# A change to a kernel

A Trainium2 kernel in raw Bass. Each change is traced through the code before it is run; then its result is given, and at the end why.

## The inputs

From the reference program:

~~~python
kernel_name = 'mk_seq_postln_d2_jaxref_r4_9a4b2d'
~~~

The reference program's inputs, by name, type and shape:

~~~text
L0_attn_x: float32 [2, 2048, 256]
L0_attn_rms1_w: float32 [256]
L0_attn_rms2_w: float32 [256]
L0_attn_in_proj_w: float32 [1024, 256]
L0_attn_conv_w: float32 [512, 4]
L0_attn_conv_b: float32 [512]
L0_attn_x_proj_w: float32 [48, 512]
L0_attn_dt_proj_w: float32 [512, 16]
L0_attn_dt_proj_b: float32 [512]
L0_attn_A_log: float32 [512, 16]
L0_attn_D_skip: float32 [512]
L0_attn_out_proj_w: float32 [256, 512]
L0_attn_fc1_w: float32 [512, 256]
L0_attn_fc1_b: float32 [512]
L0_attn_fc2_w: float32 [512, 512]
L0_attn_fc2_b: float32 [512]
L0_attn_fc3_w: float32 [256, 512]
L0_attn_fc3_b: float32 [256]
L0_ffn_Wr: float32 [256, 8]
L0_ffn_Wg: float32 [8, 256, 128]
L0_ffn_Wu: float32 [8, 256, 128]
L0_ffn_Wd: float32 [8, 128, 256]
L0_ffn_Sg: float32 [256, 256]
L0_ffn_Su: float32 [256, 256]
L0_ffn_Sd: float32 [256, 256]
L0_ffn_expert_bias: float32 [8]
L1_attn_Wq: float32 [256, 256]
L1_attn_Wk: float32 [256, 256]
L1_attn_Wv: float32 [256, 256]
L1_attn_Wo: float32 [256, 256]
L1_ffn_ln_g: float32 [256]
L1_ffn_ln_b: float32 [256]
L1_ffn_w_qkv_l: float32 [256, 1536]
L1_ffn_w_out_l: float32 [512, 256]
L1_ffn_null_q: float32 [256]
L1_ffn_rt_q: float32 [1, 256]
L1_ffn_rt_kv: float32 [1, 256]
L1_ffn_rms_g: float32 [256]
L1_ffn_w_q_h: float32 [256, 512]
L1_ffn_w_kv_h: float32 [256, 8, 128]
L1_ffn_null_kv: float32 [2, 8, 64]
L1_ffn_w_out_h: float32 [512, 256]
~~~

## The kernel

This version passes the check below. Parts that the changes do not touch are left out, as marked.

~~~python
import math
from contextlib import ExitStack
import concourse.bass as bass
from concourse import mybir
F32 = mybir.dt.float32
BF16 = mybir.dt.bfloat16
F32R = mybir.dt.float32r
I32 = mybir.dt.int32
U32 = mybir.dt.uint32
ALU = mybir.AluOpType
ACT = mybir.ActivationFunctionType
AXX = mybir.AxisListType.X
P = 128
D = 256
DH = D // P
BATCH, SEQ = 2, 2048
# ... lines 17 to 357 left out
        def since(eng, sem, count):
            if count > 0:
                eng.wait_ge(S[sem], count)
# ... lines 361 to 1135 left out
                    for mm in range(2):
                        drives(2 * (Q * i + q) + mm)
                    for mm in range(2):
                        if mm == 1 and Q * i + q + 1 < Q * GROUPS:
                            bs_came(Q * i + q + 1)
                        scans(2 * (Q * i + q) + mm)
                        if (q, mm) == (1, 1) and one:
                            gate(i - 1, 1)
                        if (q, mm) == (3, 1) and i == LAST:
                            statistic(i - 2, 0)
                        if (q, mm) == (5, 1) and two and i < LAST:
                            statistic(i - 2, 0)
                        if (q, mm) == (7, 0) and i == LAST:
                            statistic(i - 2, 1)
                        if (q, mm) == (10, 1) and two and i < LAST:
                            statistic(i - 2, 1)
                        if (q, mm) == (19, 1):
                            gate(i, 0)
                        if (q, mm) == (21, 1) and two and i < LAST:
                            statistic(i - 2, 2)
                        if (q, mm) == (23, 0) and i == LAST:
                            statistic(i - 2, 2)
                        if (q, mm) == (23, 1) and i == LAST:
                            statistic(i - 2, 3)
                        if (q, mm) == (23, 1) and two and i < LAST:
                            statistic(i - 2, 3)
                        if (q, mm) == (24, 0) and i == LAST:
                            variances(i - 2)
                        if (q, mm) == (26, 0) and two and i < LAST:
                            variances(i - 2)
                        if (q, mm) == (29, 0) and i == LAST:
                            statistic(i - 1, 0)
                        if (q, mm) == (30, 0) and i == LAST:
                            statistic(i - 1, 1)
                        if (q, mm) == (30, 0) and i == LAST:
                            statistic(i - 1, 2)
                        if (q, mm) == (31, 0) and i == LAST:
                            statistic(i - 1, 3)
                        if (q, mm) == (31, 1) and i == LAST:
                            variances(i - 1)
            def first_dt(m):
                dve.wait_ge(S["first_w"], m + 1)
                v.scalar_tensor_tensor(out=ex[:, m, :], in0=ln[:, m, :], scalar=neg_one[:, :], in1=ex[:, m, :], op0=ALU.add, op1=ALU.subtract)\
                 .then_inc(S["first_rest"] if m == 0 else S["rest_done"], 1)
                dve.wait_ge(S["first_log"], m + 1)
                dve.wait_ge(S["first_rest"] if m == 0 else S["rest_done"], 1)
                v.scalar_tensor_tensor(out=ln[:, m, :], in0=dt[:, m, :], scalar=ln_one[:, :], in1=ex[:, m, :], op0=ALU.add, op1=ALU.subtract)\
                 .then_inc(S["first_log_full"] if m == 0 else S["log_full"], 1)
                dve.wait_ge(S["dt_abs"], m + 1)
                dve.wait_ge(S["first_log_full"] if m == 0 else S["log_full"], 1)
                v.tensor_tensor(out=dt[:, m, :], in0=ramp[:, m, :], in1=ln[:, m, :], op=ALU.add).then_inc(S["first_dt"] if m == 0 else S["dt_done"], 1)
                dve.wait_ge(S["first_dt"] if m == 0 else S["dt_done"], 1)
                v.tensor_tensor(out=weight[m][:, :], in0=dt[:, m, :], in1=u[:, m, :], op=ALU.mult).then_inc(S["w_moved"], 1)
            dve.wait_ge(S["made"], MADE)
            dve.wait_ge(S["w_first"], FIRST)
            for m in range(MB):
                for k in range(CONV):
                    v.tensor_scalar(tap_of(m, k), K["ident"][:, :], conv_w[:, m, k:k + 1], None, ALU.mult).then_inc(S["taps_made"], 1)
            for m in range(MB):
                v.tensor_scalar(diag_skip[:, m, :], K["ident"][:, :], skip[:, m:m + 1], None, ALU.mult).then_inc(S["diags"], 1)
            for m in ON_DVE:
                for k in range(CONV - 1):
                    first_tap(m, k)
            dve.wait_ge(S["ln_one"], 1)
            first_dt(0)
            first_dt(1)
            bs_came(0)
            for i in range(GROUPS):
                body(i)
            gate(LAST, 1)
E = 8
FE = 128
FS = 256
UNITS = FS // P
SUNITS = GROUPS * UNITS
FRONT_GROUPS = 3
FRONT = UNITS * FRONT_GROUPS
NT = SEQ // P
NB = 2 * NT + E - 1
PAIRS_OF = -(-NB // 2)
ALL_PAIRS = BATCH * PAIRS_OF
LCH = 8
CHUNKS_OF = 2 * NT // LCH
XRING, ERING, CRING = 16, 3, 8
MOMENTS, NORMALS = {8: 3, 11: 4, 13: 5, 15: 6}, {10: 3, 13: 4, 14: 5, 15: 6}
ROOTS = (5, 9, 13, 20, 25, 29)
COLLECTED = {10: (16, 17), 11: (18, 19, 20), 12: (21, 22, 23), 13: (24, 25), 14: (26, 27), 15: (28, 29, 30, 31)}
LATE = 27
def front_extras(u, at):
    return {(2, 0): ("xT", 4, 0), (2, 1): ("xT", 4, 1), (2, 2): ("xT", 5, 0), (3, 0): ("lg", 4, 0), (3, 1): ("xT", 5, 1), (3, 2): ("lg", 5, 0),
            (4, 0): ("xT", 6, 0), (4, 1): ("xT", 6, 1), (4, 2): ("lg", 6, 0), (5, 0): ("xT", 7, 0), (5, 1): ("xT", 7, 1), (5, 2): ("lg", 7, 0)}.get((u, at))
def back_extras(u):
    return {9: (("sx", 0, 0), ("sx", 0, 1)), 10: (("sq", 0, 0), ("sq", 0, 1)), 11: (("sk", 0, 0), ("sk", 0, 1)),
            SUNITS - 1: tuple(("sv", 0, a) for a in range(GT))}.get(u, ())
def blocks_of(q):
    return min(2, NB - 2 * (q % PAIRS_OF))
FIRST_UNITS = (("xT", 0, 0), ("xT", 0, 1), ("xT", 1, 0), ("xT", 1, 1))
OPENING_UNITS = FIRST_UNITS + (("lg", 0, 0), ("xT", 2, 0), ("xT", 2, 1), ("lg", 1, 0),
                               ("xT", 3, 0), ("xT", 3, 1), ("lg", 2, 0), ("lg", 3, 0))
def moe_turns():
    order = [(unit, k % 2) for k, unit in enumerate(OPENING_UNITS)]
    order += [(front_extras(u, at), 1) for u in range(FRONT) for at in range(3) if front_extras(u, at)]
    order += [((kind, b, 0), 0) for b in range(BATCH) for kind in ("cnt", "list")]
    order += [(unit, k % 2) for k, unit in enumerate(unit for u in range(FRONT, SUNITS) for unit in back_extras(u))]
    found = {}
    for bank in range(2):
        mine = [unit for unit, at in order if at == bank]
        for turn, unit in enumerate(mine):
            found[unit] = (bank, turn, mine[turn - 1] if turn else None)
    return found
def moe_emptied(kind, i, k):
    return {"xT": ("xT_full", DH * i + k + 1), "lg": ("logit_out", i + 1), "cnt": ("cnt_used", i + 1), "list": ("lists_full", i + 1),
            "sx": ("sx_full", k + 1), "sq": ("sq_low", k + 1), "sk": ("sk_low", k + 1), "sv": ("sv_full", k + 1)}[kind]
def moe_phase(nc, X, K, Wr, Wg, Wu, Wd, Sg, Su, Sd, expert_bias):
    K["experts"] = (Wr, Wg, Wu, Wd, Sg, Su, Sd, expert_bias)
def experts_block(nc, X, K, I, T):
    Wr, Wg, Wu, Wd, Sg, Su, Sd, expert_bias = K["experts"]
    with ExitStack() as ctx:
        A = Alloc(nc, ctx, "moe")
        flat = lambda a: a[:, :, :].rearrange("p m q -> p (m q)")
        halves = lambda a: a.rearrange("p (h t) -> p h t", h=DH)
        wr, ebias = A.sb("wr", [P, DH, E]), A.sb("ebias", [P, E])
        ws, sd = A.sb("ws", [P, UNITS, 2, DH, P]), A.sb("sd", [P, UNITS, D])
        table = T["V"][:, :, :, :].rearrange("p n h d -> p (n h d)")
        EW = E * 2 * FE
        gu_in = table[:, 0:DH * EW].rearrange("p (h e c f) -> p h e c f", h=DH, e=E, c=2)
        dn_in = table[:, DH * EW:DH * EW + E * D].rearrange("p (e d) -> p e d", e=E)
        later = K["wqkv"][:, :, :].rearrange("p h e -> p (h e)")
        silu, prod = ([later[:, (2 * n + k) * GN:(2 * n + k + 1) * GN] for k in range(2)] for n in range(2))
        xT = [T["qh"], T["ql"], T["kh"], A.sb("xT3", [P, DH, GN]), T["xT"], A.sb("xT5", [P, DH, GN]), A.sb("xT6", [P, DH, GN]), halves(later[:, 4 * GN:6 * GN])]
        xrow = [nc.dram_tensor(f"token_rows{b}", (SEQ, D), F32).ap() for b in range(BATCH)]
        erow = [nc.dram_tensor(f"expert_rows{b}", (NB * P, D), F32).ap() for b in range(BATCH)]
        wide = T["wide"]
        x_ring = [wide[:, k * 2 * D:(k + 1) * 2 * D].bitcast(F32).rearrange("p (b d) -> p b d", b=2) for k in range(XRING)]
        c_ring = [wide[:, (XRING + k) * 2 * D:(XRING + k + 1) * 2 * D].bitcast(F32).rearrange("p (s d) -> p s d", s=2) for k in range(CRING)]
        xbT = [flat(T["qh"])[:, k * GN:(k + 1) * GN].rearrange("p (b h r) -> p b h r", b=2, h=DH) for k in range(2)]
        sil, hid = ([flat(T["ql"])[:, (2 * n + k) * D:(2 * n + k + 1) * D].rearrange("p (b f) -> p b f", b=2) for k in range(2)] for n in range(2))
        hT = [flat(T["kl"])[:, k * D:(k + 1) * D].rearrange("p (b r) -> p b r", b=2) for k in range(2)]
        eo = [flat(T["kh"])[:, 0:GN], flat(T["kh"])[:, GN:2 * GN], flat(T["kl"])[:, GN:2 * GN]]
        hot_r = [flat(T[n]).bitcast(BF16).rearrange("p (j r) -> p j r", j=LCH) for n in ("wq", "wk")]
        vb = [flat(T[n]).bitcast(BF16)[:, 0:LCH * NB * 2].rearrange("p (j k c) -> p j k c", j=LCH, c=2) for n in ("wv", "wo")]
        hot_b = A.sb("hot_b", [P, LCH, NB], BF16)
        before, ones = A.sb("before", [P, P], BF16), A.sb("all", [P, P], BF16)
        rank, go_on = A.sb("rank", [P, NT, E]), A.sb("go_on", [P, E, NT])
        iota_r, iota_b, steps, one8 = A.sb("iota_r", [P, P]), A.sb("iota_b", [P, NB]), A.sb("steps", [P, NT]), A.sb("one8", [P, E])
        ptok, ttok = A.sb("ptok", [P, 1]), A.sb("ttok", [P, NT])
        lg, eq, key, first, second = (A.sb(n, [P, NT, E]) for n in ("lg", "eq", "key", "first", "second"))
        both, incl, pos, over_n = A.sb("both", [P, E, NT], BF16), A.sb("incl", [P, E, NT]), A.sb("pos", [P, E, NT]), A.sb("over_n", [P, E, NT])
        m1, m2, km, th = (A.sb(n, [P, NT]) for n in ("m1", "m2", "km", "th"))
        nb, upto, base = (A.sb(n, [P, E]) for n in ("nb", "upto", "base"))
        past, expert = A.sb("past", [1, NB, E]), A.sb("expert", [1, NB])
        posf, rf, bf = (A.sb(n, [P, 2, NT]) for n in ("posf", "rf", "bf"))
        ru, bu = (A.sb(n, [P, 2, NT], U32) for n in ("ru", "bu"))
        p1, p2 = ([A.sb(f"{n}_{b}", [P, NT]) for b in range(BATCH)] for n in ("p1", "p2"))
        posu = [A.sb(f"posu{b}", [P, 2, NT], U32) for b in range(BATCH)]
        listu = [A.sb(f"listu{b}", [P, NB], U32) for b in range(BATCH)]
        etab = [A.sb(f"etab{b}", [1, NB], U32) for b in range(BATCH)]
        stat = [A.sb(f"stat{k}", [P, GT, 6]) for k in range(2)]
        mv, rstd = ([A.sb(f"{n}{k}", shape) for k in range(2)] for n, shape in (("mv", [P, GT, 2]), ("rstd", [P, GT])))
        pg, pu, po = ([A.ps(f"{n}{k}") for k in range(2)] for n in ("pg", "pu", "po"))
        bank = [A.ps(f"bank{k}") for k in range(2)]
        ph = bank[1]
        S = {n: A.sem(n) for n in (
            "thin_in", "shared_in", "gu_in", "dn_in", "spill0", "spill1", "consts", "xT_full", "logit_out", "route", "gap", "tanh", "weights", "both_full",
            "cnt_used", "hot_full", "listed", "lists_full", "etab_full", "gated", "upped", "silued", "prod_done", "downed", "x_added",
            "xb_turned", "xb_copied", "gu_done", "sil_done", "h_done", "h_turned", "hT_full", "eo_done", "eo_copied",
            "mix", "combined", "late_var", "late_root", "late_done", "var_done", "rstd_done", "x_done", "made", "ones", "ones_in", "next_in",
            "sx_full", "sq_high", "sq_low", "sk_high", "sk_low", "sv_full")}
        placed = [A.sem(f"placed{s}") for s in range(2)]
        bank_full = [A.sem(f"bank{k}_full") for k in range(2)]
        xg_in = [A.sem(f"xg_in{k}") for k in range(XRING)]
        cg_in = [A.sem(f"cg_in{k}") for k in range(CRING)]
        eo_out = [A.sem(f"eo_out{k}") for k in range(ERING)]
        TURN = moe_turns()
        block = ctx.enter_context(nc.Block())
        CONSTS, MADE = 13, 2
        LAST_FRONT = ("lg", GROUPS - 1, 0)
        def since(eng, sem, count):
            if count > 0:
                eng.wait_ge(S[sem], count)
        def stored(eng, pairs):
            for k in range(ERING):
                if len(range(k, pairs, ERING)):
                    eng.wait_ge(eo_out[k], 16 * len(range(k, pairs, ERING)))
        @block.sync
        def _(sp):
            sp.dma_start(wr[:, :, :], Wr.rearrange("(h p) e -> p h e", p=P)).then_inc(S["thin_in"], 16)
            sp.dma_start(ebias[:, :], expert_bias.unsqueeze(0).to_broadcast([P, E])).then_inc(S["thin_in"], 16)
            for n in range(UNITS):
                for c, src in enumerate((Sg, Su)):
                    sp.dma_start(ws[:, n, c, :, :], src[n]).then_inc(S["shared_in"], 16)
            sp.dma_start(sd[:, :, :], Sd.rearrange("(n p) d -> p n d", p=P)).then_inc(S["shared_in"], 16)
            sp.dma_start(xrow[0].rearrange("(t p) d -> p t d", p=P), X[:, 0:NT, :]).then_inc(S["spill0"], 16)
            for h in range(DH):
                for c, src in enumerate((Wg, Wu)):
                    sp.dma_start(gu_in[:, h, :, c, :], src[:, h, :, :]).then_inc(S["gu_in"], 16)
            sp.dma_start(dn_in, Wd.rearrange("e f d -> f e d")).then_inc(S["dn_in"], 16)
            sp.wait_ge(S["late_done"], GT)
            sp.dma_start(xrow[1].rearrange("(t p) d -> p t d", p=P), X[:, NT:2 * NT, :]).then_inc(S["spill1"], 16)
            for q in range(ALL_PAIRS):
                b, k = divmod(q, PAIRS_OF)
                if q == PAIRS_OF:
                    sp.wait_ge(S["lists_full"], BATCH)
                    for n in "qkvo":
                        sp.dma_start(T["w" + n][:, :, :], I["L1_attn_W" + n].rearrange("(h p) e -> p h e", p=P)).then_inc(S["next_in"], 16)
                sp.wait_ge(S["eo_copied"], q + 1)
                n = blocks_of(q)
                sp.dma_start(erow[b][2 * k * P:(2 * k + n) * P, :].rearrange("(c p) d -> p c d", p=P),
                             eo[q % ERING][:, 0:n * D].rearrange("p (c d) -> p c d", c=n)).then_inc(eo_out[q % ERING], 16)
            sp.wait_ge(S["sq_low"], DH)
            for k, (at, src) in enumerate(((0, T["qh"]), (SD, T["qh"]), (2 * SD, T["ql"]))):
                for s in range(2):
                    if k:
                        sp.wait_ge(placed[s], 16 * k)
                    sp.dma_start(T["QP0"][64 * s + at:64 * s + at + SD, :, :].bitcast(F32), src[:, s, :]).then_inc(placed[s], 16)
            sp.wait_ge(S["sk_low"], DH)
            sp.wait_ge(S["ones"], 1)
            sp.wait_ge(S["xb_turned"], ALL_PAIRS)
            for s in range(2):
                for half in range(2):
                    at = 64 * s + SROWS - 1
                    sp.dma_start(T["KP"][at:at + 1, :, half * GN:(half + 1) * GN].bitcast(F32), table[0:SH // 2, 6 * GN:7 * GN])\
                      .then_inc(S["ones_in"], 16)
            for k, (at, src) in enumerate(((0, T["kh"]), (SD, T["kl"]), (2 * SD, T["kh"]))):
                for s in range(2):
                    sp.wait_ge(placed[s], 16 * (3 + k))
                    sp.dma_start(T["KP"][64 * s + at:64 * s + at + SD, :, 0:GN].bitcast(F32), src[:, s, :]).then_inc(placed[s], 16)
            sp.wait_ge(S["thin_in"], 32)
            sp.wait_ge(S["shared_in"], 80)
            sp.wait_ge(S["gu_in"], 64)
            sp.wait_ge(S["dn_in"], 16)
            sp.wait_ge(S["spill0"], 16)
            sp.wait_ge(S["spill1"], 16)
            sp.wait_ge(S["next_in"], 64)
            sp.wait_ge(S["ones_in"], 64)
            stored(sp, ALL_PAIRS)
            for s in range(2):
                sp.wait_ge(placed[s], 96)
        @block.gpsimd
        def _(pool):
            g = nc.gpsimd
            ready = Steps(pool, S["consts"])
            ready.then(g.iota(rank[:, :, :], pattern=[[0, NT], [-1, E]], base=E, channel_multiplier=0, allow_small_or_imprecise_dtypes=True))
            ready.then(g.memset(before[:, :], 1.0))
            ready.then(g.memset(ones[:, :], 1.0))
            ready.then(g.memset(one8[:, :], 1.0))
            ready.then(g.iota(iota_r[:, :], pattern=[[1, P]], base=0, channel_multiplier=0, allow_small_or_imprecise_dtypes=True))
            ready.then(g.iota(iota_b[:, :], pattern=[[1, NB]], base=0, channel_multiplier=0, allow_small_or_imprecise_dtypes=True))
            ready.then(g.iota(steps[:, :], pattern=[[P, NT]], base=0, channel_multiplier=0, allow_small_or_imprecise_dtypes=True))
            ready.then(g.iota(ttok[:, :], pattern=[[P, NT]], base=0, channel_multiplier=0, allow_small_or_imprecise_dtypes=True))
            ready.then(g.iota(ptok[:, :], pattern=[[0, 1]], base=0, channel_multiplier=1, allow_small_or_imprecise_dtypes=True))
            ready.then(g.memset(go_on[:, :, :], 1.0))
            ready.chain(g.memset(T["band"][:, :], 0.0))
            ready.then(g.memset(go_on[:, :, 0], 0.0))
            ready.chain(g.affine_select(out=before[:, :], in_=before[:, :], compare_op=ALU.is_gt, fill=0.0, base=0, pattern=[[1, P]],
                                        channel_multiplier=-1))
            ready.chain(g.affine_select(out=T["band"][:, :], in_=T["band"][:, :], compare_op=ALU.is_ge, fill=-BIG, base=-1,
                                        pattern=[[1, KEYS]], channel_multiplier=-1))
            ready.then(g.affine_select(out=T["band"][:, :], in_=T["band"][:, :], compare_op=ALU.is_ge, fill=-BIG, base=P,
                                       pattern=[[-1, KEYS]], channel_multiplier=1))
            pool.wait_ge(S["late_var"], 1)
            g.tensor_tensor(out=rstd[1][:, :], in0=mv[1][:, :, 1], in1=K["neghalf"][:, 0:GT], op=ALU.pow).then_inc(S["late_root"], 1)
            def fetch(q):
                b, k = divmod(q, PAIRS_OF)
                if k == 0:
                    pool.wait_ge(S["lists_full"], b + 1)
                    pool.wait_ge(S[f"spill{b}"], 16)
                since(pool, "xb_turned", q - XRING + 1)
                for c in range(blocks_of(q)):
                    at = bass.IndirectOffsetOnAxis(ap=listu[b][:, 2 * k + c:2 * k + c + 1], axis=0)
                    g.indirect_dma_start(out=x_ring[q % XRING][:, c, :], out_offset=None, in_=xrow[b], in_offset=at).then_inc(xg_in[q % XRING], 16)
            def collect(m):
                b, t = divmod(m, NT)
                if t == 0:
                    stored(pool, (b + 1) * PAIRS_OF)
                since(pool, "combined", m - CRING + 1)
                for s in range(2):
                    at = bass.IndirectOffsetOnAxis(ap=posu[b][:, s, t:t + 1], axis=0)
                    g.indirect_dma_start(out=c_ring[m % CRING][:, s, :], out_offset=None, in_=erow[b], in_offset=at).then_inc(cg_in[m % CRING], 16)
            def root(j):
                pool.wait_ge(S["var_done"], j + 1)
                since(pool, "x_done", GT * (j - 1))
                g.tensor_tensor(out=rstd[j % 2][:, :], in0=mv[j % 2][:, :, 1], in1=K["neghalf"][:, 0:GT], op=ALU.pow).then_inc(S["rstd_done"], 1)
            ahead = ALL_PAIRS - 4
            for q in range(ahead):
                fetch(q)
            for m in range(TILES):
                collect(m)
                if m < ALL_PAIRS - ahead:
                    fetch(ahead + m)
                if m in ROOTS:
                    root(ROOTS.index(m))
            for j in range(len(ROOTS), GROUPS - 1):
                root(j)
        @block.tensor
        def _(pe):
            t = nc.tensor
            def take(*unit):
                b, turn_, before_ = TURN[unit]
                if before_:
                    name, count_ = moe_emptied(*before_)
                    pe.wait_ge(S[name], count_)
                return bank[b]
            def fill(ins, *unit):
                ins.then_inc(bank_full[TURN[unit][0]], 1)
            def extra(kind, i, k):
                to = take(kind, i, k)
                if kind == "xT":
                    if i == GROUPS - 1:
                        pe.wait_ge(S["late_done"], GT)
                    for a in range(GT):
                        ins = t.transpose(to[:, a * P:(a + 1) * P], X[:, i * GT + a, k * P:(k + 1) * P], K["ident"][:, :])
                if kind == "lg":
                    pe.wait_ge(S["xT_full"], DH * (i + 1))
                    for a in range(GT):
                        for hh in range(DH):
                            ins = t.matmul(to[:, a * E:(a + 1) * E], xT[i][:, hh, a * P:(a + 1) * P], wr[:, hh, :],
                                           start=(hh == 0), stop=(hh == DH - 1))
                if kind == "cnt":
                    pe.wait_ge(S["both_full"], i + 1)
                    pe.wait_ge(S["consts"], CONSTS)
                    counted = both[:, :, :].rearrange("p e t -> p (e t)")
                    t.matmul(to[:, 0:P], before[:, :], counted, start=True, stop=True)
                    ins = t.matmul(to[:, P:2 * P], ones[:, :], counted, start=True, stop=True)
                if kind == "sx":
                    if k == 0:
                        pe.wait_ge(S["hT_full"], ALL_PAIRS)
                        pe.wait_ge(S["x_done"], GT)
                    for a in range(GT):
                        ins = t.transpose(to[:, a * P:(a + 1) * P], X[:, a, k * P:(k + 1) * P], K["ident"][:, :])
                if kind in ("sq", "sk"):
                    pe.wait_ge(S["next_in"], 64)
                    pe.wait_ge(S["sx_full"], DH)
                    w_ = T["wq" if kind == "sq" else "wk"]
                    for hh in range(DH):
                        ins = t.matmul(to[:, :], w_[:, hh, k * P:(k + 1) * P], T["xT"][:, hh, :], start=(hh == 0), stop=(hh == DH - 1))
                if kind == "sv":
                    for hh in range(DH):
                        ins = t.matmul(to[:, 0:D], T["xT"][:, hh, k * P:(k + 1) * P], T["wv"][:, hh, :], start=(hh == 0), stop=(hh == DH - 1))
                fill(ins, kind, i, k)
            def list_chunk(b, c):
                if c == 0:
                    take("list", b, 0)
                pe.wait_ge(S["hot_full"], CHUNKS_OF * b + c + 1)
                for j in range(LCH):
                    ins = t.matmul(bank[0][:, 0:2 * NB], hot_r[c % 2][:, j, :], vb[c % 2][:, j, :, :].rearrange("p k c -> p (k c)"),
                                   start=(c == 0 and j == 0), stop=(c == CHUNKS_OF - 1 and j == LCH - 1))
                if c < CHUNKS_OF - 1:
                    ins.then_inc(S["listed"], 1)
                else:
                    fill(ins, "list", b, 0)
            def gate(u):
                g_, n = divmod(u, UNITS)
                if u == 0:
                    pe.wait_ge(S["shared_in"], 80)
                if n == 0:
                    pe.wait_ge(S["xT_full"], DH * (g_ + 1))
                since(pe, "silued", u - 1)
                if u == FRONT:
# ... lines 1495 to 1517 left out
            def turn_rows(q):
                pe.wait_ge(xg_in[q % XRING], 16 * sum(blocks_of(k) for k in range(q % XRING, q + 1, XRING)))
# ... lines 1520 to 1522 left out
                for c in range(blocks_of(q)):
                    for hh in range(DH):
                        at = (DH * c + hh) * P
                        ins = t.transpose(pg[q % 2][:, at:at + P], x_ring[q % XRING][:, c, hh * P:(hh + 1) * P], K["ident"][:, :])
                ins.then_inc(S["xb_turned"], 1)
            where = {}
            def look_up(q):
                b, k = divmod(q, PAIRS_OF)
# ... lines 1531 to 1629 left out
        def _(act):
# ... lines 1631 to 1646 left out
            def rows_turned(q):
                act.wait_ge(S["xb_turned"], q + 1)
# ... lines 1649 to 1661 left out
            def out_rows(q):
# ... lines 1663 to 1665 left out
                if q >= ERING:
                    act.wait_ge(eo_out[q % ERING], 16 * (q // ERING))
                n = blocks_of(q)
                a_.activation(eo[q % ERING][:, 0:n * D], po[q % 2][:, 0:n * D], ACT.Copy).then_inc(S["eo_copied"], 1)
# ... lines 1670 to 1710 left out
        def _(dve):
            v = nc.vector
            st, mix = Steps(dve, S["route"]), Steps(dve, S["mix"])
            added, mixed = Steps(dve, S["x_added"]), Steps(dve, S["combined"])
# ... lines 1715 to 1745 left out
            def route_places(b):
# ... lines 1747 to 1749 left out
                st.then(v.tensor_tensor(out=over_n[:, :, :], in0=over(incl[:, :, NT - 1], NT), in1=each(steps[:, :], E), op=ALU.is_gt))
# ... lines 1751 to 1757 left out
                st.chain(v.scalar_tensor_tensor(out=pos[:, :, :], in0=over(base[:, :], NT), scalar=float(P), in1=pos[:, :, :],
# ... lines 1759 to 1771 left out
            def list_chunk(b, c):
                s, lo = divmod(c * LCH, NT)
# ... lines 1774 to 1825 left out
            def adds(g_):
                dve.wait_ge(S[f"spill{g_ * GT // NT}"], 16)
                for half in range(2):
                    some = slice(g_ * GT + 2 * half, g_ * GT + 2 * half + 2)
                    dve.wait_ge(S["downed"], 2 * g_ + half + 1)
                    if g_ >= FRONT_GROUPS:
                        since(dve, "combined", mixed.n)
# ... lines 1833 to 1846 left out
            def combine(m):
                b, t_ = divmod(m, NT)
                dve.wait_ge(cg_in[m % CRING], 32 * (m // CRING + 1))
# ... lines 1850 to 1852 left out
                mix.chain(v.scalar_tensor_tensor(out=X[:, m, :], in0=c_ring[m % CRING][:, 0, :], scalar=p1[b][:, t_:t_ + 1], in1=X[:, m, :],
                                                 op0=ALU.mult, op1=ALU.add))
                v.scalar_tensor_tensor(out=X[:, m, :], in0=c_ring[m % CRING][:, 1, :], scalar=p2[b][:, t_:t_ + 1], in1=X[:, m, :],
                                       op0=ALU.mult, op1=ALU.add).then_inc(S["combined"], 1)
                mixed.n += 1
            def moments(j):
                dve.wait_ge(S["combined"], GT * (j + 1))
# ... lines 1860 to 1872 left out
            def collected(m):
                combine(m)
                if m % GT == GT - 1 and m < NT - 1:
# ... lines 1876 to 1922 left out
            for q in range(ALL_PAIRS + 2):
# ... lines 1924 to 1931 left out
                if 0 <= q - LATE < NT:
                    collected(q - LATE)
            for m in range(ALL_PAIRS + 2 - LATE, NT):
# ... lines 1935 to 2001 left out
def sliding_phase(nc, X, K, I):
# ... lines 2003 to 2005 left out
    with ExitStack() as ctx:
        A = Alloc(nc, ctx, "both")
        T = {n: A.sb(n, [P, DH, GN]) for n in ("xT", "qh", "ql", "kh", "kl")}
# ... lines 2009 to 2011 left out
        T["QP0"], wide = A.sb("QP0", [P, SH // 2, GN], F32R), A.sb("wide", [P, KEYS_ + 2 * QUERIES], F32R)
        T["wide"] = wide[:, :]
        T["KP"] = wide[:, 0:KEYS_].rearrange("p (i t) -> p i t", i=SH // 2)
        for k in range(1, QR):
            T[f"QP{k}"] = wide[:, KEYS_ + (k - 1) * QUERIES:KEYS_ + k * QUERIES].rearrange("p (i t) -> p i t", i=SH // 2)
# ... lines 2017 to 2052 left out
        def since(eng, sem, count):
            if count > 0:
                eng.wait_ge(S[sem], count)
# ... lines 2056 to 2507 left out
def light_phase(nc, X, K, I, R, out):
    T = BT
    with ExitStack() as ctx:
# ... lines 2511 to 2533 left out
        ones, before = A.sb("ones", [P, P]), A.sb("before", [P, P])
# ... lines 2535 to 2611 left out
        wide = lambda a: over(a[:, :], T)
# ... lines 2613 to 2620 left out
        def since(eng, sem, count):
            if count > 0:
                eng.wait_ge(S[sem], count)
# ... lines 2624 to 3325 left out
        def _(dve):
# ... lines 3327 to 3404 left out
            def route_move(i):
# ... lines 3406 to 3410 left out
                st.then(tt(out=d[:, :, :], in0=s[:, :, :], in1=wide(na), op=ALU.min))
                st.chain(v.tensor_scalar(mlow[:, :], na[:, :], 0.0, None, ALU.min))
                tt(out=d[:, :, :], in0=d[:, :, :], in1=wide(mlow), op=ALU.subtract).then_inc(S["moved"], 1)
# ... lines 3414 to 3418 left out
            def route_keys():
                st.chain(tt(out=s[:, :, :], in0=s[:, :, :], in1=wide(na), op=ALU.subtract))
# ... lines 3421 to 3438 left out
            def route_flags():
                st.chain(tt(out=lt[:, :, :], in0=key[:, :, :], in1=wide(cut), op=ALU.is_lt))
                st.chain(v.tensor_reduce(part[:, :], lt[:, :, :], AXX, ALU.add))
                tt(out=eq[:, :, :], in0=key[:, :, :], in1=wide(cut), op=ALU.is_equal).then_inc(S["flagged"], 1)
# ... lines 3443 to 3747 left out
~~~

## The check

Each version is built for the chip and then run in the instruction-level simulator with its race detector on. The run must end, and the outputs must be finite and agree with the reference within bounds. A version can fail by a data race, a semaphore race, a deadlock, NaN or inf, wrong values, a read of memory that it has not written, or a refusal by the build. The simulator fills memory that was never written with NaN and refuses most reads of bytes that still belong to an earlier tile.

## Change 1, to the kernel above

~~~diff
--- before.py
+++ after.py
@@ -1216,7 +1216,7 @@
 ALL_PAIRS = BATCH * PAIRS_OF
 LCH = 8
 CHUNKS_OF = 2 * NT // LCH
-XRING, ERING, CRING = 16, 3, 8
+XRING, ERING, CRING, CFROM = 4, 3, 8, 16
 MOMENTS, NORMALS = {8: 3, 11: 4, 13: 5, 15: 6}, {10: 3, 13: 4, 14: 5, 15: 6}
 ROOTS = (5, 9, 13, 20, 25, 29)
 COLLECTED = {10: (16, 17), 11: (18, 19, 20), 12: (21, 22, 23), 13: (24, 25), 14: (26, 27), 15: (28, 29, 30, 31)}
@@ -1267,7 +1267,7 @@
         erow = [nc.dram_tensor(f"expert_rows{b}", (NB * P, D), F32).ap() for b in range(BATCH)]
         wide = T["wide"]
         x_ring = [wide[:, k * 2 * D:(k + 1) * 2 * D].bitcast(F32).rearrange("p (b d) -> p b d", b=2) for k in range(XRING)]
-        c_ring = [wide[:, (XRING + k) * 2 * D:(XRING + k + 1) * 2 * D].bitcast(F32).rearrange("p (s d) -> p s d", s=2) for k in range(CRING)]
+        c_ring = [wide[:, (CFROM + k) * 2 * D:(CFROM + k + 1) * 2 * D].bitcast(F32).rearrange("p (s d) -> p s d", s=2) for k in range(CRING)]
         xbT = [flat(T["qh"])[:, k * GN:(k + 1) * GN].rearrange("p (b h r) -> p b h r", b=2, h=DH) for k in range(2)]
         sil, hid = ([flat(T["ql"])[:, (2 * n + k) * D:(2 * n + k + 1) * D].rearrange("p (b f) -> p b f", b=2) for k in range(2)] for n in range(2))
         hT = [flat(T["kl"])[:, k * D:(k + 1) * D].rearrange("p (b r) -> p b r", b=2) for k in range(2)]
~~~

### Trace

1. The diff, in order.
 - Hunk 1: `XRING` goes 16 to 4, and `CFROM = 16` is new. It touches `x_ring`, the `xg_in` semaphores, the slot index `q % XRING` and the wait in `fetch`.
 - Hunk 2: `c_ring` starts at `CFROM + k` instead of `XRING + k`, inside `wide`.

2. Addresses. `c_ring[k]` covers columns (16+k)*512 to (17+k)*512 of `wide`, so slots 0..7 span 8192..12288. Before the change `XRING` was 16, so the bytes are the same. `x_ring` now covers 0..2048 and nothing overlaps. `CFROM` is defined beside `XRING` before use. No bounds question is left.

3. Counts. `NT` = 2048/128 = 16, `NB` = 2*16+8-1 = 39, `PAIRS_OF` = 20, `ALL_PAIRS` = 40. `blocks_of(q)` is 2, except 1 for q = 19 and 39. `ahead` = 36.

4. Do the `xg_in` totals survive four slots? `fetch` increments `xg_in[q % XRING]` by 16 per block. `turn_rows` waits for `16 * sum(blocks_of(k) for k in range(q % XRING, q + 1, XRING))`.
 - q = 0: 32. q = 4: slot 0, 64.
 - q = 19: slot 3, pairs 3, 7, 11, 15, 19, giving 16*9 = 144.
 - q = 39: slot 3, ten pairs, two of them single, giving 16*18 = 288.
 The fetch side produces the same totals.

5. Can two fetches of one slot be in flight together? `since(pool, "xb_turned", q - XRING + 1)` gives for q = 4 a wait for 1, which means pair 0 has been turned. That turn itself waited for the slot's full count, so DMA increments of two generations never mix. The transposes have also finished reading before the slot is overwritten: the increment sits on the last transpose, and matmuls complete in order on that engine. Both race suspicions are closed by this wait.

6. What does the shorter ring do to Pool's program order? The loop is `for q in range(ahead): fetch(q)`, then `collect(m)`, then `fetch(ahead + m)`. The last fetch before any collect is q = 35.
 - Before: it waits for `xb_turned` >= 35-16+1 = 20.
 - After: it waits for 35-4+1 = 32, so pair 31 must be turned before `collect(0)` is issued.

7. Who needs `collect(0)`? The Vector queue runs `for q in range(ALL_PAIRS + 2)` with `if 0 <= q - LATE < NT: collected(q - LATE)`, and `LATE` is 27. In its trip 27 it calls `combine(0)`, whose `dve.wait_ge(cg_in[m % CRING], 32 * (m // CRING + 1))` is a wait for 32 on `cg_in[0]`. Only `collect(0)` supplies that. Vector's later trips stay behind this wait, since its queue is FIFO.

8. Can the tensor queue turn pair 31 while Vector is parked in trip 27?
 - `turn_rows(31)` writes `pg[1]`.
 - The staging for rows and hidden values is two deep: `pg`, `pu`, `po`, `xbT`, `sil`, `hid`, `hT`.
 - Vector's two extra trips suggest stages up to two pairs behind the loop index, so by trip 27 it has served roughly pair 27 or an earlier one.
 - Pair 31 is four beyond that.
 The bodies of Vector's trips and of the tensor loop are left out, so the exact lead is not printed. A lead of four would have to run through two-slot buffers, in a tensor program that interleaves later stages of earlier pairs.

9. A middle trip checks the early part. `fetch(20)` waits for `lists_full` >= 2, `spill1` and `xb_turned` >= 17. Vector has no combine before trip 27, so pairs up to the high twenties flow. `fetch(30)` waits for 27 turned and `fetch(31)` for 28, which are reachable. `fetch(35)` needs 32 and is the tight one.

10. Does the old ring confirm where the slack lay? With 16 slots, `fetch(35)` needed 20 turned, long met by trip 27. `collect(0)` then needed only `stored(pool, 20)`, the 20 pairs of batch 0. `fetch(36)` follows `collect(0)` and needed 21. With 4 slots it needs 33, and `fetch(39)` needs 36. Meanwhile collects 0..3 are the only ones issued before `fetch(39)`, so Vector could reach at most the combine of m = 4, in trip 31, with 36 pairs required. The same lead is demanded again.

11. The cycle: Pool at `fetch(35)` or close to it waits for `xb_turned` 32. The tensor queue waits for Vector's work on a pair past 27. Vector waits for `cg_in[0]`. `cg_in[0]` waits for Pool to pass `fetch(35)`. No printed line breaks it.

12. Weighing: addresses, semaphore totals and slot reuse hold. The fault expected first is the circular wait among Pool, the tensor queue and Vector, independent of timing. The remaining doubt is the unprinted lead of the tensor queue over Vector. The forecast is a deadlock.

Verdict before the run: it deadlocks (chance of passing: 12 in 100).

### Result

The version deadlocked.

~~~text
DeadlockException: Deadlock detected!
simulate(): machine quiescent with 5 timeline(s) still parked — deadlock:
  Core 0: PE waits for DVE, DVE waits for PL, PL waits for PE.
  Core 0: PE is stuck at I-16505 (EventSemaphore, just before kernel.py:1555): moe_h_done (Sem129) is 28 and must be >= 29. DVE I-18258 (TensorTensor, kernel.py:1841) would add 1, but comes 6 instructions after I-18249, where DVE is stuck; 11 more instructions would add to it.
  Core 0: DVE is stuck at I-18249 (EventSemaphore, just before kernel.py:1853): moe_cg_in0 (Sem160) is 0 and must be >= 32. PL I-13889 (DMACopy, kernel.py:1414) would add 16, but comes 6 instructions after I-13879, where PL is stuck; 7 more instructions would add to it.
  Core 0: PL is stuck at I-13879 (RegisterMove, just before kernel.py:1406): moe_xb_turned (Sem125) is 31 and must be >= 32. PE I-16513 (Matmult, kernel.py:1526) would add 1, but comes 7 instructions after I-16505, where PE is stuck; 8 more instructions would add to it.
  Core 0: SP is stuck at I-13541 (DMACopy, kernel.py:1343): moe_eo_copied (Sem133) is 27 and must be >= 28. ACT I-17693 (Activation, kernel.py:1669) would add 1, but comes 3 instructions after I-17689, where ACT is stuck; 12 more instructions would add to it.
  Core 0: ACT is stuck at I-17689 (EventSemaphore, just before kernel.py:1653): moe_xb_turned (Sem125) is 31 and must be >= 32. PE I-16513 (Matmult, kernel.py:1526) would add 1, but comes 7 instructions after I-16505, where PE is stuck; 8 more instructions would add to it.
~~~

## Trying a fix

Step 11 names this cycle: at `fetch(35)` Pool needs `xb_turned` 32 and has 31, PE needs `h_done` 29 and has 28, and Vector needs `cg_in0` 32 and has 0. `XRING = 4` outdated `ahead = ALL_PAIRS - 4`; collects must start earlier.

~~~diff
--- before.py
+++ after.py
@@ -1417,5 +1417,5 @@
                 since(pool, "x_done", GT * (j - 1))
                 g.tensor_tensor(out=rstd[j % 2][:, :], in0=mv[j % 2][:, :, 1], in1=K["neghalf"][:, 0:GT], op=ALU.pow).then_inc(S["rstd_done"], 1)
-            ahead = ALL_PAIRS - 4
+            ahead = ALL_PAIRS - 6
             for q in range(ahead):
                 fetch(q)
~~~

With `ahead` 34, `fetch(33)` needs 30 turned pairs, and 31 were reached before `combine(0)`. Each later fetch needs one more, while each combine likely frees one more turn, so a margin of one stays. `fetch(39)` follows `collect(5)` and precedes `root(0)`, so no root separates the fetches. Slots and totals are unchanged. The remaining risks are an uneven lead in left-out lines and a later reader of `wide` columns that the longer ring used to fill. Chance of passing: 86 in 100.

The patched version passed the check.

The run confirms that starting the collects two fetches earlier breaks the cycle; it was not repeated on a chip. The patch cures the fault and keeps the four slots. It gives up having fetches 34 and 35 issued before `collect(0)`. That each combine frees one more turn rests on left-out lines, as the forecast's "likely" says. By the count, and if each combine does so, `ahead = ALL_PAIRS - 5` would do without margin, or five slots with the old `ahead`; neither was run.

## Why change 1 failed

Each engine executes its waits in program order, so a wait never ends when an instruction behind it on the same queue is needed, through the other engines, to supply it. The rule comes from the code and the message. Before the change, 16 slots made the last fetch before the collects wait for only 20 turned pairs. On a chip the same waits would hang; the debugging page of the Trainium skill lists unsatisfiable semaphore waits as a cause of hangs (not run).

The trace in hindsight. Steps 6 and 7 decided it. Step 8 rested on left-out lines and a guess at how far the tensor queue leads Vector; the failing run supplied that lead. The trace named no second fault, and the patched version's pass shows none.

To carry over. When a ring is made shorter, recompute its reuse wait at the last trip issued before each other job on the same queue, and check that the engines can reach that count before they need that job.
